# A change to a kernel

A Trainium2 kernel in Tile. Each change is traced through the code before it is run; then its result is given, and at the end why.

## The reference

~~~python
import numpy as np
import jax
import jax.numpy as jnp
def _softmax(x, axis=-1):
    return jax.nn.softmax(x, axis=axis)
def _gelu(x):
    return jax.nn.gelu(x, approximate=True)
def _silu(x):
    return jax.nn.silu(x)
def _sigmoid(x):
    return jax.nn.sigmoid(x)
def _layernorm(x, axis=-1, eps=1e-05):
    m = jnp.mean(x, axis=axis, keepdims=True)
    v = jnp.var(x, axis=axis, keepdims=True)
    return (x - m) / jnp.sqrt(v + eps)
def _scatter_add(tgt, idx, src, axis=0):
    return tgt.at[idx].add(src)
def _segment_sum(src, seg, n):
    return jax.ops.segment_sum(src, seg, n)
kernel_name = 'mk_gnn_resnorm_d1_gnn_r8_99b27d'
def setup_inputs(seed: int=0):
    np.random.seed(seed)
    _w = jnp.asarray
    def _rec_inputs():
        import jax
        import jax.numpy as jnp
        _gk = jax.random.key(seed)
        x = -0.0003713 + 1 * jax.random.normal(jax.random.fold_in(_gk, 1), (6250, 128), jnp.float32)
        _s = jax.random.randint(jax.random.fold_in(_gk, 2), (100000,), 0, 6250, jnp.int32)
        _d = jax.random.randint(jax.random.fold_in(_gk, 3), (100000,), 0, 6250, jnp.int32)
        _loop = jnp.arange(6250, dtype=jnp.int32)
        src = jnp.concatenate([_s, _d, _loop])
        dst = jnp.concatenate([_d, _s, _loop])
        _o = jnp.argsort(dst, stable=True)
        src = src[_o]
        dst = dst[_o]
        edge_attr_128 = 5.93493e-05 + 1.00006 * jax.random.normal(jax.random.fold_in(_gk, 11), (206250, 128), jnp.float32)
        return (x, src, dst, edge_attr_128)
    x, src, dst, edge_attr_128 = _rec_inputs()
    def _L0_gnn_setup():
        import jax, jax.numpy as jnp
        import numpy as np
        N_NODES = 12500
        N_EDGES = 75000
        HIDDEN = 128
        key = jax.random.key(seed)
        ks = jax.random.split(key, 12)
        s = 0.05
        x = jax.random.normal(ks[0], (N_NODES, HIDDEN), dtype=jnp.float32)
        edge_index = jax.random.randint(ks[1], (2, N_EDGES), 0, N_NODES, dtype=jnp.int64)
        edge_features = jax.random.normal(ks[2], (N_EDGES, HIDDEN), dtype=jnp.float32)
        global_feat = jax.random.normal(ks[3], (1, HIDDEN), dtype=jnp.float32)
        W_c = jax.random.normal(ks[4], (3 * HIDDEN, HIDDEN), dtype=jnp.float32) * s
        b_c = jnp.zeros((HIDDEN,), dtype=jnp.float32)
        W1 = jax.random.normal(ks[5], (HIDDEN, HIDDEN), dtype=jnp.float32) * s
        b1 = jnp.zeros((HIDDEN,), dtype=jnp.float32)
        W2 = jax.random.normal(ks[6], (HIDDEN, HIDDEN), dtype=jnp.float32) * s
        b2 = jnp.zeros((HIDDEN,), dtype=jnp.float32)
        W3 = jax.random.normal(ks[7], (HIDDEN, HIDDEN), dtype=jnp.float32) * s
        b3 = jnp.zeros((HIDDEN,), dtype=jnp.float32)
        return {'x': x, 'edge_index': edge_index, 'edge_features': edge_features, 'global_feat': global_feat, 'W_c': W_c, 'b_c': b_c, 'W1': W1, 'b1': b1, 'W2': W2, 'b2': b2, 'W3': W3, 'b3': b3}
    _L0_gnn_all = _L0_gnn_setup()
    _L0_gnn_in = {k: v for k, v in _L0_gnn_all.items() if k in ('global_feat', 'W_c', 'b_c', 'W1', 'b1', 'W2', 'b2', 'W3', 'b3')}
    del _L0_gnn_all
    return {'x': x, 'src': src, 'dst': dst, 'edge_attr_128': edge_attr_128, 'L0_gnn_global_feat': _L0_gnn_in['global_feat'], 'L0_gnn_W_c': _L0_gnn_in['W_c'], 'L0_gnn_b_c': _L0_gnn_in['b_c'], 'L0_gnn_W1': _L0_gnn_in['W1'], 'L0_gnn_b1': _L0_gnn_in['b1'], 'L0_gnn_W2': _L0_gnn_in['W2'], 'L0_gnn_b2': _L0_gnn_in['b2'], 'L0_gnn_W3': _L0_gnn_in['W3'], 'L0_gnn_b3': _L0_gnn_in['b3']}
def reference(x, src, dst, edge_attr_128, L0_gnn_global_feat, L0_gnn_W_c, L0_gnn_b_c, L0_gnn_W1, L0_gnn_b1, L0_gnn_W2, L0_gnn_b2, L0_gnn_W3, L0_gnn_b3):
    import jax
    import jax.numpy as jnp
    def _L0_gnn_ref(x, edge_index, edge_features, global_feat, W_c, b_c, W1, b1, W2, b2, W3, b3):
        import jax, jax.numpy as jnp
        import numpy as np
        N_NODES = 12500
        N_EDGES = 75000
        HIDDEN = 128
        n = x.shape[0]
        row = edge_index[0]
        edge_aggr = jnp.zeros((n, HIDDEN), dtype=x.dtype).at[row].add(edge_features)
        reps = n // global_feat.shape[0]
        global_expand = jnp.repeat(global_feat, reps, axis=0)
        combined = jnp.concatenate([x, edge_aggr, global_expand], axis=-1) @ W_c + b_c
        h = jax.nn.softplus(combined @ W1 + b1)
        h = jax.nn.softplus(h @ W2 + b2)
        return h @ W3 + b3
    edge_index = jnp.stack([src, dst])
    x = _layernorm(x + _L0_gnn_ref(x, edge_index, edge_attr_128, L0_gnn_global_feat, L0_gnn_W_c, L0_gnn_b_c, L0_gnn_W1, L0_gnn_b1, L0_gnn_W2, L0_gnn_b2, L0_gnn_W3, L0_gnn_b3), axis=-1)
    return x
_drawn_inputs = setup_inputs
def setup_inputs(seed=0):
    import zlib
    import numpy as np
    out = dict(_drawn_inputs(seed))
    spreads = {'L0_gnn_b_c': (0.0, 0.8),
     'L0_gnn_b1': (0.0, 0.8),
     'L0_gnn_b2': (0.0, 0.303),
     'L0_gnn_b3': (0.0, 0.1)}
    factors = {}
    for name, (base, spread) in spreads.items():
        noise = np.random.default_rng([zlib.crc32(name.encode()), seed]).standard_normal(out[name].shape)
        drawn = base * np.exp(spread * noise) if base else spread * noise
        out[name] = jnp.asarray(drawn.astype(out[name].dtype))
    for name, factor in factors.items():
        out[name] = (out[name] * factor).astype(out[name].dtype)
    return out
~~~

## The kernel

This version passes the check below. Parts that the changes do not touch are left out, as marked.

~~~python
from contextlib import ExitStack
import concourse.bass as bass
import concourse.tile as tile
from concourse import mybir
from concourse._compat import with_exitstack
F32 = mybir.dt.float32
BF16 = mybir.dt.bfloat16
F16 = mybir.dt.float16
I32 = mybir.dt.int32
I16 = mybir.dt.int16
U8 = mybir.dt.uint8
AF = mybir.ActivationFunctionType
ALU = mybir.AluOpType
DVE = mybir.EngineType.DVE
PSUM = bass.MemoryType.PSUM
# ... lines 16 to 30 stand in the diff
PAIRS = 3
THREE = 3
MARK = 1024
# ... lines 34 to 46 stand in the diff
FIRST = 24.0
# ... lines 48 to 54 stand in the diff
SPAN = 48
SUMS = 2
# ... lines 57 to 79 left out
):
    nc = tc.nc
    N, D = x.shape
    E = edge_attr.shape[0]
    assert D == P and E >= P
    NB = -(-N // BL)
    TB = sum(GROUPS)
    NC = 2 * TB
    assert NB <= SB and NB % 2 == 0
    KB = QUAD * SB
# ... lines 90 to 94 left out
    W = D + 1
    groups = []
    s0 = 0
    for pairs in GROUPS:
        groups.append((s0, s0 + pairs))
        s0 += pairs
    G = len(groups)
# ... lines 102 to 127 stand in the diff
    dram = ctx.enter_context(tc.tile_pool(name="dram", bufs=1, space=bass.MemoryType.DRAM))
    iota_f = const.tile([P, BL + 1], F32, name="iota_f")
# ... lines 130 to 132 left out
    ident = const.tile([P, P], F32, name="ident")
    ident_h = const.tile([P, P], BF16, name="ident_h")
# ... lines 135 to 154 left out
    rows_by = dram.tile([ROWS_ALL, ROW], F32, name="rows_by")
# ... lines 156 to 158 left out
        for _ in range(2):
# ... lines 160 to 162 left out
    def sync_dma(out, in_):
        return nc.sync.dma_start(out, in_).ins
    def blocks_of(w):
        return [(lo, hi, r) for lo, hi, r in ((0, w // P, P), (w // P, -(-w // P), w % P)) if lo < hi]
    def node_rows_of(pool, n0, n, bufs, load=sync_dma):
        t = pool.tile([P, 4, D], F32, name="x_sb", bufs=bufs)
        for lo, hi, r in blocks_of(n):
            m0 = n0 + lo * P
# ... lines 171 to 177 stand in the diff
        return ps.tile([P, 4 * P], F32, name="sorted", bufs=BANKS)
    def small_bank():
        return ps.tile([P, 4, P], F32, name="small", bufs=2)
    with ExitStack() as phase:
        rows_p = phase.enter_context(tc.tile_pool(name="rows", bufs=ROWS))
        sort_p = phase.enter_context(tc.tile_pool(name="sort", bufs=5))
        pairs_in = phase.enter_context(tc.tile_pool(name="pairs_in", bufs=2))
        per = phase.enter_context(tc.tile_pool(name="per", bufs=2))
        keep = phase.enter_context(tc.tile_pool(name="keep", bufs=1))
# ... lines 187 to 209 left out
        pair_i = keep.tile([PN, NC], I32, name="pair_i")
        pair_block = keep.tile([PN, NC], BF16, name="pair_block")
        pair_low = pair_i.bitcast(F32)
# ... lines 213 to 228 stand in the diff
        quad_of = keep.tile([KB, QUAD], F32, name="quad_of")
        twice = keep.tile([P, P], F32, name="twice")
        half_p = keep.tile([P, 1], F32, name="half_p")
        def scratch(name):
            return per.tile([P, 4 * P], F32, name=name, bufs=1)
# ... lines 234 to 265 left out
        def apart(ins, mine, others, keep=()):
            for other in others:
                tc.declare_no_dep(ins, group=other, keep=keep, reason="no two edges have one position, "
                                  "and what is read or filled is apart from what is scattered")
# ... lines 270 to 294 stand in the diff
                while part:
                    b, lo, hi = part[0]
# ... lines 297 to 303 stand in the diff
        slots_done, pairs_done = set(), set()
        def positions(g):
            s0, s1 = groups[g]
            steps = []
            sets = range(0, 2 * (s1 - s0), STEP)
            quads = 2 * (s1 - s0) // QUAD
# ... lines 310 to 313 left out
            got = {}
            own = {}
            def opened():
# ... lines 317 to 325 stand in the diff
            steps.append(opened)
            in_set, small_of = {}, {}
# ... lines 328 to 338 left out
            def counted(ts):
                small = whole(small_bank())
                small_of["counts", ts] = small
                for t in ts:
                    for q in range(per_set(t)):
                        k = t // QUAD + q - ts[0] // QUAD
                        nc.tensor.matmul(
                            small[:KB, k:k + SPAN],
                            in_set[t][:, q * QUAD:(q + 1) * QUAD].rearrange("p t b -> p (t b)"),
# ... lines 348 to 388 stand in the diff
                spread_of[t] = spread
                nc.vector.scalar_tensor_tensor(
                    spread, iota_ps[:KB, :KB].unsqueeze(1).to_broadcast([KB, per_set(t), KB]),
                    part_f[:KB],
                    own["starts"][:, 0, q0:q0 + per_set(t)].unsqueeze(2).to_broadcast([KB, per_set(t), KB]),
                    op0=ALU.is_equal, op1=ALU.mult)
            def ranked(t):
                small_of[t] = whole(small_bank())
                pr = small_of[t][:PN, :size(t) * NB]
                spread = spread_of.pop(t)
                nc.tensor.matmul(pr, rank_h, in_set.pop(t)[:, :, :NB], start=True, stop=False)
                for q in range(per_set(t)):
                    nc.tensor.matmul(
                        pr[:, q * QUAD * NB:(q + 1) * QUAD * NB], ones_h[:KB, :PN],
                        spread[:, q].rearrange("k (t b) -> k t b", b=SB)[:, :, :NB],
                        start=False, stop=(q == per_set(t) - 1))
            def slot_set(t):
                nc.vector.tensor_reduce(
                    slot_of[g][:PN, t:t + size(t)],
                    small_of.pop(t)[:PN, :size(t) * NB].rearrange("p (t b) -> p t b", b=NB),
                    axis=mybir.AxisListType.X, op=ALU.max)
                slots_done.update((g, t + c) for c in range(size(t)))
# ... lines 411 to 420 stand in the diff
                total = per.tile([KB, 2, Q_MAX], F32, name="total", bufs=2)
                here = own["earlier"][:, :, :quads]
                for k in range(2):
                    nc.vector.tensor_tensor_scan(total[:, k, :quads], enough[:, :quads],
                                                 small[:, 2 * k], totalled[k], op0=ALU.min, op1=ALU.add)
# ... lines 426 to 449 stand in the diff
                def flagged(value, than, op):
                    nonlocal flag
                    v.tensor_scalar(most_of[:, flag:flag + 1], value, than, None, op0=op)
                    flag += 1
                if g == G - 1:
                    flagged(total[:, 0, quads - 1:quads], bucket_of[:, 6:7], ALU.is_gt)
                    flagged(total[:, 1, quads - 1:quads], MIXED * P + 0.5, ALU.is_gt)
                flag = 6 * g + 2
                much = per.tile([KB, 6], F32, name="much")
                v.tensor_reduce(much[:, 0:1], own["starts"][:, 1, :quads],
                                axis=mybir.AxisListType.X, op=ALU.max)
                flagged(much[:, 0:1], P - 0.5, ALU.is_gt)
                over = per.tile([KB, 2, Q_MAX], F32, name="over", bufs=1)[:, :, :quads]
                v.tensor_sub(over, total[:, :, :quads], awaited[:, :, :quads])
                v.tensor_reduce(much[:, 1:3], over, axis=mybir.AxisListType.X, op=ALU.min)
                v.tensor_reduce(much[:, 3:4], over[:, 0], axis=mybir.AxisListType.X, op=ALU.max)
                for k in range(2):
                    v.tensor_scalar(much[:, 4 + k:5 + k], awaited[:, k, 0:1], float(2 * s0 // QUAD),
                                    None, op0=ALU.mult)
                v.tensor_sub(much[:, 1:3], much[:, 1:3], much[:, 4:6])
                v.tensor_sub(much[:, 3:4], much[:, 3:4], much[:, 4:5])
                for k in range(2):
# ... lines 472 to 493 stand in the diff
                        far[:, k:k + 1], None, op0=ALU.mult)
                got["jump"] = jump
# ... lines 496 to 504 left out
            def paired(t):
                q0, past = t // QUAD, spread_of.pop(("pair", t))
                ts = batch_of[t]
# ... lines 508 to 516 left out
            def pair_set2(ts):
# ... lines 518 to 526 left out
                for h in range(2):
                    rows = slice(64 * h, 64 * h + 64)
                    nc.vector.tensor_scalar(pair_of[g][rows, t // 2:(t + n) // 2],
                                            two[rows, :, h], 0.0, None, op0=ALU.max)
# ... lines 531 to 537 stand in the diff
                lanes.setdefault(k, []).extend(todo)
            nb = -(-len(sets) // BATCH)
# ... lines 540 to 542 left out
            base = 0
            for ts in batches:
                n = len(ts)
# ... lines 546 to 558 stand in the diff
            at_step(end + 1 + 2 * APART, (0, goals))
            end += 1 + 3 * APART
# ... lines 561 to 566 left out
            for k in range(max(lanes) + 1):
                steps.append(lambda todo=sorted(lanes.get(k, []), key=lambda e: e[0]): [
                    step() for _, step in todo])
# ... lines 570 to 629 stand in the diff
                    late = scattered[max(0, col // 2 - LANES):col // 2] if col // 2 > awaits[0] else []
                    awaits[0] = max(awaits[0], col // 2)
                    for one in late:
# ... lines 633 to 644 stand in the diff
                hots_of[n] = hot
                q = a
# ... lines 647 to 653 stand in the diff
                        hot[:, q - a:q - a + m],
                        chunks[j][:, lo:hi + 1:step, D:W].to_broadcast([P, m, BL]),
                        iota_ps.unsqueeze(1).to_broadcast([P, m, BL]), op=ALU.is_equal)
                    q += m
# ... lines 658 to 664 stand in the diff
                        add()
                    parts_of[v] = ps.tile([P, 2, BL], F32, name="part", bufs=SUMS)
                    met[v] = []
                part = parts_of[v]
                for q in range(a, e):
                    b = all_of[q][1]
# ... lines 671 to 686 stand in the diff
                begun.update(new)
                for bs, to in ((new, True), ([b for b in got if b not in new], False)):
# ... lines 689 to 701 stand in the diff
                while opened < j or (opened + 1 < len(loads) and opened + 1 <= j + AHEAD - 1
# ... lines 703 to 783 left out
            two = rows_p.tile([P, LOAD_COLS, W], F32, name="rows")
# ... lines 785 to 874 left out
        def tables():
            v = nc.vector
            def cmp(out, in_, s, op, op1=None, s1=None):
                v.tensor_scalar(out, in_, s, s1, op0=op, **({"op1": op1} if op1 else {}))
            part = part_f[:KB]
# ... lines 880 to 886 left out
            cmp(at[:, 4:5], at[:, 0:1], -float(SB), ALU.mult)
# ... lines 888 to 924 stand in the diff
            v = nc.vector
            def cmp(out, in_, s, op, op1=None, s1=None):
# ... lines 927 to 946 stand in the diff
            cmp(twice[:, :64], iota_f[:, :64], 2.0, ALU.mult)
# ... lines 948 to 957 left out
        with tc.manual_schedule(engines={ET.PE, ET.DVE, ET.Activation, ET.SP}):
            nc.scalar.add_instruction(mybir.InstLoadActFuncSet(
                name=nc.get_next_instruction_name(), act_func_set_id=TABLES))
# ... lines 961 to 967 stand in the diff
            for pairs in pair_sets:
# ... lines 969 to 1057 left out
        assert sum(len(p) for p in parts) == len(tiles)
# ... lines 1059 to 1177 left out
    slow = ctx.enter_context(tc.tile_pool(name="slow", bufs=1))
# ... lines 1179 to 1243 left out
def kernel(**inputs):
# ... lines 1245 to 1249 left out
    for name in _INS:
        a = np.ascontiguousarray(inputs[name])
        arrays[f"in_{name}"] = a
        args.append(nc.dram_tensor(f"in_{name}", a.shape, mybir.dt.from_np(a.dtype),
                                   kind="ExternalInput").ap())
    args.append(nc.dram_tensor("out_0", inputs["x"].shape, F32, kind="ExternalOutput").ap())
# ... lines 1256 to 1259 left out
~~~

## The check

Each version is built for the chip and then run in the instruction-level simulator with its race detector on. The run must end, and the outputs must be finite and agree with the reference within bounds. A version can fail by a data race, a semaphore race, a deadlock, NaN or inf, wrong values, a read of memory that it has not written, or a refusal by the build. The simulator fills memory that was never written with NaN and refuses most reads of bytes that still belong to an earlier tile. Tile gives a tile its slot at its first write; tiles of one tag take their slots in the order in which the code first writes them, while other ready work may be reordered; a deadlock over slots is found when the kernel is built. The race detector takes semaphore waits and drains, with what follows from them, as order. Queue order serves between TensorE's matmuls and transposes, except in the row-tile case below; on another engine it does not order a compute instruction's write after an earlier compute instruction's read, whatever the distance. It also counts as data races, when nothing orders them, two engines on one PSUM bank and 32-partition quadrant, reads included; two matmuls from different row tiles of one tiling mode into one bank and quadrant; and two Pool instructions in which different Q7 cores both read or both write the same 16 partitions, the cores being counted from each operand's start partition. A wait on an engine's compute instruction covers its earlier compute instructions. Most reads of SBUF or PSUM bytes last written under another tensor's name are refused, padding included.

## Change 1, to the kernel above

~~~diff
--- before.py
+++ after.py
@@ -16,15 +16,17 @@
 P = 128
 BL = 196
 EPS = 1e-5
-GROUPS = (26, 74, 124, 138, 138, 138, 138, 138)
-ROOM, MIXED = 53, 4
-ROWS_PER, MIXED_PER = 3.5386, 0.2486
-ROWS_SD, MIXED_SD = 1.985, 0.432
-LEAST = 4.2
+GROUPS = (26, 74, 122, 124, 124, 126, 126, 124)
+ROOM, MIXED = 46, 8
+ROOMS = (46, 40, 46)
+ROWS_PER = (3.3126, 2.8437, 3.3282)
+MIXED_PER = 0.5
+ROWS_SD, MIXED_SD = 2.016, 0.5
+LEAST, LEAST_MIXED = 3.9, 3.6
 ABOVE = 1200.0
-TARGETS = (1, 4, 9, 15, 21, 27, 33, 38, 42, 45, 47)
+TARGETS = (1, 4, 8, 13, 18, 23, 28, 32, 34, 35)
 LOAD_COLS = 16
-PN = 113
+PN = 122
 STEP = 16
 QUAD = 4
 SB = 32
@@ -34,13 +36,13 @@
 FAR = float(1 << 15)
 SPLIT = 112
 SOONER = 9
-LOAD_CHUNKS = 12
-AHEAD = 4
+LOAD_CHUNKS = 8
+AHEAD = 6
 FILL = 3
 ROW = 136
 SETS = 6
 FILL_BUCKETS = 4
-FILLS, FILLED_BY = (8.0, 150.0), 124
+FILLS, FILLED_BY = (8.0, 340.0), 300
 HALF = 4
 SCATTER = 1.3
 LOADED, CODED, COMPARED, GATHERED, SETTLED = 36.0, 21.0, 17.5, 14.0, 10.5
@@ -48,7 +50,7 @@
 SHARE = 2
 PREP, LAG = 0.85, 11.0
 TOGETHER, BEHIND = 2, 1
-MATCHED, MULTIPLIED, RATE = 7.0, 1.5, 0.58
+MATCHED, MULTIPLIED, RATE = 9.0, 1.5, 0.58
 NODES = (3, 6)
 APART = 3
 BATCH = 4
@@ -102,26 +104,25 @@
     B_MAX = max(GROUPS)
     Q_MAX = 2 * B_MAX // QUAD
     assert Q_MAX <= 128
-    SUPER = 2 * (ROOM + MIXED)
-    ROWS_ALL = NB // 2 * SUPER * P
-    full = (N - (NB - 1) * BL) / BL
-    share = [1.0] * (NB - 1) + [full]
+    STRIDE = ROOM + 2 * MIXED
+    ROWS_ALL = NB * STRIDE * P
+    kind = [0] + [1] * (NB - 2) + [2]
+    rooms = [ROOMS[of] for of in kind]
     def below(g):
         n = 2 * groups[g][1]
-        return LEAST * ROWS_SD * n ** 0.5, LEAST * MIXED_SD * n ** 0.5
+        return LEAST * ROWS_SD * n ** 0.5, LEAST_MIXED * MIXED_SD * n ** 0.5
     def group_of(col):
         return next(g for g in range(G) if col <= 2 * groups[g][1])
     def sure(b, col):
         if col >= NC:
             return rooms[b]
-        return max(0, int((share[b] * ROWS_PER * col - below(group_of(col))[0] - 2) // P))
+        return max(0, int((ROWS_PER[kind[b]] * col - below(group_of(col))[0] - 2) // P))
     def sure_mixed(col):
         if col >= NC:
             return MIXED
         return max(0, int((MIXED_PER * col - below(group_of(col))[1] - 2) // P))
     def first_chunk(b, mixed=False):
-        return b // 2 * SUPER + (ROOM if mixed else b % 2 * (ROOM + 2 * MIXED))
-    rooms = [ROOM] * (NB - 1) + [ROOM - round((1 - full) * ROWS_PER * NC / P)]
+        return b * STRIDE - (2 * MIXED if mixed else 0)
     def used(col):
         return PN if col < NF else PN - 1
     const = ctx.enter_context(tc.tile_pool(name="const", bufs=1))
@@ -171,7 +172,7 @@
             load(t[:r, lo:hi, :],
                  x[m0:m0 + (hi - lo) * r, :].rearrange("(b p) d -> p b d", p=r))
         return t
-    sums_p = ctx.enter_context(tc.tile_pool(name="chunks", bufs=4))
+    sums_p = ctx.enter_context(tc.tile_pool(name="chunks", bufs=AHEAD))
     hots = ctx.enter_context(tc.tile_pool(name="hots", bufs=4))
     ps = ctx.enter_context(tc.tile_pool(name="ps", bufs=1, space=PSUM))
     def bank():
@@ -213,16 +214,12 @@
         dump = keep.tile([P, 1], F32, name="dump")
         by_slot = keep.tile([P, P], F32, name="by_slot")
         rank_h = keep.tile([PN, PN], BF16, name="rank_h")
-        unit_h = keep.tile([KB, KB], BF16, name="unit_h")
         lower_h = keep.tile([KB, KB], BF16, name="lower_h")
         same_h = keep.tile([KB, KB], BF16, name="same_h")
         earlier_h = keep.tile([KB, KB], BF16, name="earlier_h")
-        differ_h = keep.tile([KB, KB], BF16, name="differ_h")
+        through_h = keep.tile([KB, KB], BF16, name="through_h")
         lower_or_all_h = keep.tile([KB, KB], BF16, name="lower_or_all_h")
         before_f = keep.tile([KB, KB], F32, name="before_f")
-        after_f = keep.tile([KB, KB], F32, name="after_f")
-        unmixed_f = keep.tile([KB, KB], F32, name="unmixed_f")
-        mixed_f = keep.tile([KB, KB], F32, name="mixed_f")
         bucket_of = keep.tile([KB, 7], F32, name="bucket_of")
         enough = keep.tile([KB, Q_MAX], F32, name="enough")
         awaited = keep.tile([KB, 2, Q_MAX], F32, name="awaited")
@@ -270,25 +267,23 @@
             tc.add_to_no_dep_group(mine, ins)
         def fill_rows():
             todo = []
-            def some(b, n, step, lo, hi):
+            def some(b, n, lo, hi):
                 k = hi - lo
-                rows = rows_by.rearrange("(s j) c -> s j c", j=SUPER * P)[
-                    b:b + n * step:step, lo * P:hi * P, :] if n > 1 else rows_by[
-                    (b * SUPER + lo) * P:(b * SUPER + hi) * P, :].unsqueeze(0)
+                rows = rows_by.rearrange("(s j) c -> s j c", j=STRIDE * P)[
+                    b:b + n, lo * P:hi * P, :]
                 ins = sync_dma(rows.rearrange("b (p k) c -> p b (k c)", k=k),
                                fill[:, :k * ROW].unsqueeze(1).to_broadcast([P, n, k * ROW]))
                 apart(ins, "direct", ["scatter"])
                 fills.append(ins)
             parts = []
-            for h in range(3):
+            for h in range(2):
                 spans = []
-                for k in range(NB // 2):
-                    b = 2 * k + h % 2
-                    lo, hi = (sure(b, NC - 1), rooms[b]) if h < 2 else (2 * sure_mixed(NC - 1), 2 * MIXED)
-                    at = (0, ROOM + 2 * MIXED, ROOM)[h]
+                for b in range(NB - h):
+                    lo, hi = ((sure(b, NC - 1), rooms[b]),
+                              (ROOM + 2 * sure_mixed(NC - 1), STRIDE))[h]
                     n = -(-(hi - lo) // FILL)
-                    cuts = [at + lo + (hi - lo) * c // n for c in range(n + 1)]
-                    spans.append([(k, *c) for c in zip(cuts, cuts[1:])])
+                    cuts = [lo + (hi - lo) * c // n for c in range(n + 1)]
+                    spans.append([(b, *c) for c in zip(cuts, cuts[1:])])
                 for c in range(max(map(len, spans))):
                     parts.append([of[c] for of in spans if c < len(of)])
             for part in parts:
@@ -297,7 +292,7 @@
                     n = 1
                     while n < min(FILL_BUCKETS, len(part)) and part[n] == (b + n, lo, hi):
                         n += 1
-                    todo.append(lambda b=b, n=n, lo=lo, hi=hi: some(b, n, 1, lo, hi))
+                    todo.append(lambda b=b, n=n, lo=lo, hi=hi: some(b, n, lo, hi))
                     del part[:n]
             return todo
         slot_of, pair_of, totalled = {}, {}, [0.0, 0.0]
@@ -317,9 +312,8 @@
                 if sets:
                     slot_of[g] = per.tile([P, 2 * B_MAX], F32, name="slot", bufs=3)
                     pair_of[g] = per.tile([P, B_MAX], I32, name="pair", bufs=3)
-                    own["odd"] = per.tile([KB, Q_MAX], BF16, name="odd", bufs=1)
+                    own["odd"] = per.tile([KB, 2, Q_MAX], BF16, name="odd", bufs=1)
                     own["evens"] = per.tile([KB, Q_MAX], BF16, name="evens", bufs=1)
-                    own["mixed"] = per.tile([KB, Q_MAX], BF16, name="mixed", bufs=1)
                     own["alone"] = per.tile([KB, Q_MAX], BF16, name="alone", bufs=1)
                     own["starts"] = per.tile([KB, 2, Q_MAX], F32, name="starts", bufs=2)
                     own["earlier"] = per.tile([KB, 2, Q_MAX], F32, name="earlier", bufs=1)
@@ -348,41 +342,37 @@
                             ones_h[:PN, :SPAN], start=True, stop=True)
             def quads_of(ts):
                 return slice(ts[0] // QUAD, ts[-1] // QUAD + per_set(ts[-1]))
-            def odd_set(ts):
-                at = quads_of(ts)
-                n = at.stop - at.start
-                odd_i = per.tile([KB, BATCH * STEP // QUAD], I32, name="odd_i")[:, :n]
-                nc.vector.tensor_copy(odd_i, small_of["counts", ts][:KB, :n])
-                nc.vector.tensor_scalar(odd_i, odd_i, 1, None, op0=ALU.bitwise_and)
-                nc.vector.tensor_copy(own["odd"][:, at], odd_i)
-            def differed(ts):
-                at = quads_of(ts)
-                nc.tensor.matmul(small_of["counts", ts][:KB, P:P + at.stop - at.start], differ_h,
-                                 own["odd"][:, at], start=True, stop=True)
             def even_set(ts):
                 at = quads_of(ts)
                 n = at.stop - at.start
-                small = small_of["counts", ts][:KB]
-                count, differ = small[:, :n], small[:, P:P + n]
-                nc.vector.scalar_tensor_tensor(own["mixed"][:, at], differ, 0.0, own["odd"][:, at],
-                                               op0=ALU.is_equal, op1=ALU.mult)
-                nc.vector.tensor_scalar(own["evens"][:, at], differ, 1.0, None, op0=ALU.is_equal)
-                nc.vector.tensor_add(own["evens"][:, at], own["evens"][:, at], count)
-                nc.vector.tensor_sub(own["alone"][:, at], own["evens"][:, at], own["mixed"][:, at])
+                nc.vector.tensor_scalar(own["evens"][:, at], small_of["counts", ts][:KB, :n],
+                                        1.0, None, op0=ALU.max)
             def evened(ts):
                 at = quads_of(ts)
                 n = at.stop - at.start
-                for k, by in enumerate((lower_h, lower_or_all_h)):
-                    nc.tensor.matmul(small_of["counts", ts][:KB, (2 + k) * P:(2 + k) * P + n], by,
+                for k, by in enumerate((lower_h, through_h, lower_or_all_h)):
+                    nc.tensor.matmul(small_of["counts", ts][:KB, (1 + k) * P:(1 + k) * P + n], by,
                                      own["evens"][:, at], start=True, stop=True)
             def started(ts):
                 at = quads_of(ts)
                 n = at.stop - at.start
-                small = small_of.pop(("counts", ts))[:KB, 2 * P:].rearrange("k (a q) -> k a q", a=2)
-                nc.vector.tensor_scalar(own["starts"][:, 0, at], small[:, 0, :n], 0.0, None,
+                small = small_of["counts", ts][:KB].rearrange("k (a q) -> k a q", a=4)
+                nc.vector.tensor_scalar(own["starts"][:, 0, at], small[:, 1, :n], 0.0, None,
                                         op0=ALU.add)
-                nc.vector.tensor_scalar(own["starts"][:, 1, at], small[:, 1, :n], -1.0, None,
+                nc.vector.tensor_scalar(own["starts"][:, 1, at], small[:, 3, :n], -1.0, None,
                                         op0=ALU.add)
+            def odd_set(ts):
+                at = quads_of(ts)
+                n = at.stop - at.start
+                small = small_of.pop(("counts", ts))[:KB].rearrange("k (a q) -> k a q", a=4)
+                odd_i = per.tile([KB, 2, BATCH * STEP // QUAD], I32, name="odd_i")[:, :, :n]
+                odd, alone = own["odd"][:, :, at], own["alone"][:, at]
+                nc.vector.tensor_copy(odd_i, small[:, 1:3, :n])
+                nc.vector.tensor_scalar(odd_i, odd_i, 1, None, op0=ALU.bitwise_and)
+                nc.vector.tensor_copy(odd, odd_i)
+                nc.vector.scalar_tensor_tensor(alone, odd[:, 1], bucket_of[:, 1:2], own["evens"][:, at],
+                                               op0=ALU.mult, op1=ALU.add)
+                nc.vector.tensor_sub(alone, alone, odd[:, 0])
             def rank_set(t):
                 q0 = t // QUAD
                 spread = pairs_in.tile([KB, STEP // QUAD, P], BF16, name="spread", bufs=3)[:, :per_set(t), :KB]
@@ -411,10 +401,10 @@
             def all_sets():
                 small = whole(small_bank())
                 small_of["all"] = small
-                for k, of in enumerate(("alone", "mixed")):
+                for k, of in enumerate((own["alone"], own["odd"][:, 0])):
                     for n, by in enumerate((same_h, earlier_h)):
                         c = (2 * k + n) * P
-                        nc.tensor.matmul(small[:KB, c:c + quads], by, own[of][:, :quads],
+                        nc.tensor.matmul(small[:KB, c:c + quads], by, of[:, :quads],
                                          start=True, stop=True)
             def all_sets2():
                 small = small_of.pop("all")[:KB].rearrange("k (a q) -> k a q", a=4)[:, :, :quads]
@@ -426,24 +416,25 @@
                     totalled[k] = total[:, k, quads - 1:quads]
                     nc.vector.tensor_sub(here[:, k], total[:, k, :quads], small[:, 2 * k])
                     nc.vector.tensor_add(here[:, k], here[:, k], small[:, 2 * k + 1])
-                starts, mixed = own["starts"][:, 0, :quads], own["mixed"][:, :quads]
+                starts, mixed = own["starts"][:, 0, :quads], own["odd"][:, 0, :quads]
+                base = per.tile([KB, 1], F32, name="base")
+                nc.vector.tensor_scalar(base, bucket_of[:, 0:1], -float(P * mixed_drift), None,
+                                        op0=ALU.mult)
                 nc.vector.scalar_tensor_tensor(here[:, 0], here[:, 0], -float(P * drift), starts,
                                                op0=ALU.add, op1=ALU.subtract)
-                nc.vector.scalar_tensor_tensor(here[:, 0], mixed, bucket_of[:, 1:2], here[:, 0],
-                                               op0=ALU.mult, op1=ALU.add)
+                nc.vector.tensor_sub(here[:, 0], here[:, 0], mixed)
                 nc.vector.scalar_tensor_tensor(here[:, 1], here[:, 1], 2.0, starts,
                                                op0=ALU.mult, op1=ALU.subtract)
-                nc.vector.scalar_tensor_tensor(here[:, 1], here[:, 1], -float(P * mixed_drift), mixed,
+                nc.vector.scalar_tensor_tensor(here[:, 1], here[:, 1], base, mixed,
                                                op0=ALU.add, op1=ALU.add)
                 own["total"] = total
             def goals():
                 goal = whole(small_bank())
                 small_of["goals"] = goal
                 here = own["earlier"]
-                for k, (by, of) in enumerate(((before_f, mixed_f), (after_f, unmixed_f))):
-                    for n, m in enumerate((by, of)):
-                        nc.tensor.matmul(goal[:KB, k * P:k * P + quads], m, here[:, n, :quads],
-                                         start=(n == 0), stop=(n == 1))
+                for n, m in enumerate((before_f, ident[:KB, :KB])):
+                    nc.tensor.matmul(goal[:KB, :quads], m, here[:, n, :quads],
+                                     start=(n == 0), stop=(n == 1))
             def all_sets3():
                 total, v = own["total"], nc.vector
                 flag = 6 * g
@@ -472,22 +463,20 @@
                     flagged(much[:, 1 + k:2 + k], -below(g)[k], ALU.is_lt)
                 flagged(much[:, 3:4], ABOVE, ALU.is_gt)
             def goals3():
-                by = small_of.pop("goals")[:KB].rearrange("k (a q) -> k a q", a=4)
+                by = small_of.pop("goals")[:KB, :quads]
+                here = own["earlier"][:, :, :quads]
+                nc.vector.tensor_sub(here[:, 0], here[:, 0], here[:, 1])
                 jump = per.tile([KB, Q_MAX, 2, 2 * QUAD], F16, name="jump", bufs=1)
                 far = per.tile([KB, 2], F32, name="far")
                 nc.vector.scalar_tensor_tensor(
                     far[:, 0:1], bucket_of[:, 0:1], float(ROOM + mixed_drift - drift),
                     bucket_of[:, 2:3], op0=ALU.mult, op1=ALU.add)
-                nc.vector.scalar_tensor_tensor(
-                    far[:, 1:2], bucket_of[:, 0:1], float(2 * MIXED + drift - mixed_drift),
-                    bucket_of[:, 4:5], op0=ALU.mult, op1=ALU.add)
-                nc.vector.scalar_tensor_tensor(
-                    far[:, 1:2], bucket_of[:, 3:4], float(drift), far[:, 1:2],
-                    op0=ALU.mult, op1=ALU.add)
-                for k in range(2):
+                nc.vector.tensor_scalar(far[:, 1:2], bucket_of[:, 0:1], float(2 * MIXED - mixed_drift),
+                                        float(drift), op0=ALU.mult, op1=ALU.add)
+                for k, goal in enumerate((by, here[:, 0])):
                     nc.vector.tensor_tensor(
                         jump[:, :quads, k, :QUAD],
-                        by[:, k, :quads].unsqueeze(2).to_broadcast([KB, quads, QUAD]),
+                        goal.unsqueeze(2).to_broadcast([KB, quads, QUAD]),
                         quad_of.unsqueeze(1).to_broadcast([KB, quads, QUAD]), op=ALU.mult)
                     nc.vector.tensor_scalar(
                         jump[:, :quads, k, QUAD:], quad_of.unsqueeze(1).to_broadcast([KB, quads, QUAD]),
@@ -531,7 +520,7 @@
                 pairs_done.update((g, t // 2 + c) for c in range(n // 2))
             if not sets:
                 return steps
-            drift, mixed_drift = (round(per_col * 2 * s0 / P) for per_col in (ROWS_PER, 2 * MIXED_PER))
+            drift, mixed_drift = (round(per_col * 2 * s0 / P) for per_col in (ROWS_PER[1], 2 * MIXED_PER))
             spread_of = {}
             lanes = {}
             def at_step(k, *todo):
@@ -546,13 +535,13 @@
                 gap = 4 * n - 1
                 for k, t in enumerate(ts):
                     at_step(base + 4 * k, (6, lambda t=t: count_set(t)))
-                    at_step(base + gap + 5 * APART + 5 * k, (2, lambda t=t: rank_set(t)))
-                    at_step(base + gap + 6 * APART + 5 * k, (1, lambda t=t: ranked(t)))
-                    at_step(base + gap + 7 * APART + 5 * k, (0, lambda t=t: slot_set(t)))
-                for k, step in enumerate((counted, odd_set, differed, even_set, evened, started)):
+                    at_step(base + gap + 4 * APART + 5 * k, (2, lambda t=t: rank_set(t)))
+                    at_step(base + gap + 5 * APART + 5 * k, (1, lambda t=t: ranked(t)))
+                    at_step(base + gap + 6 * APART + 5 * k, (0, lambda t=t: slot_set(t)))
+                for k, step in enumerate((counted, even_set, evened, started, odd_set)):
                     at_step(base + gap + APART * k, (-k, lambda step=step, ts=ts: step(ts)))
                 base += 8 * n
-                end = base - 8 * n + gap + 5 * APART
+                end = base - 8 * n + gap + 4 * APART
             at_step(end + 1, (-1, all_sets))
             at_step(end + 1 + APART, (0, all_sets2))
             at_step(end + 2 + APART, (1, all_sets3))
@@ -570,60 +559,83 @@
             return steps
         summed = {"to": 0}
         def visits():
-            found = []
-            for k in range(NB // 2):
-                done, mixed_done = {2 * k: 0, 2 * k + 1: 0}, 0
-                for v in range(len(TARGETS)):
-                    if v < len(TARGETS) - 1:
-                        to = TARGETS[v] + k * (TARGETS[v + 1] - TARGETS[v]) * 2 // NB
-                        col = next(c for c in range(QUAD, NC, QUAD) if sure(0, c) >= to)
-                    else:
-                        col = NC
-                    of = []
-                    for b in (2 * k, 2 * k + 1):
-                        a = [(0, b, j) for j in range(done[b], max(done[b], sure(b, col)))]
-                        if b % 2 == 0:
-                            a += [(1 + h, b + h, j) for h in range(2)
-                                  for j in range(mixed_done, sure_mixed(col))]
-                        done[b] = max(done[b], sure(b, col))
-                        of.append(a)
-                    mixed_done = max(mixed_done, sure_mixed(col))
-                    if any(of):
-                        found.append((col, k, of))
-                assert done == {2 * k: rooms[2 * k], 2 * k + 1: rooms[2 * k + 1]} and mixed_done == MIXED
+            found, done, mixed_done = [], [0] * NB, [0] * NB
+            def visit(order, col, b0, b1):
+                of = []
+                for b in (b0, b1):
+                    if b is None:
+                        continue
+                    if b == b1 and b0 is not None:
+                        to = sure_mixed(col)
+                        for h in range(2):
+                            of += [(1 + h, b - 1 + h, j) for j in range(mixed_done[b], to)]
+                        mixed_done[b] = max(mixed_done[b], to)
+                    to = max(done[b], sure(b, col))
+                    of += [(0, b, j) for j in range(done[b], to)]
+                    done[b] = to
+                if of:
+                    found.append((col, order, b0, b1, of))
+            for v in range(len(TARGETS) - 1):
+                for k in range(NB // 2 + v % 2):
+                    to = TARGETS[v] + k * (TARGETS[v + 1] - TARGETS[v]) * 2 // NB
+                    col = next(c for c in range(QUAD, NC, QUAD) if sure(1, c) >= min(to, TARGETS[-1]))
+                    b = 2 * k - v % 2
+                    visit(k, col, b if b >= 0 else None, b + 1 if b + 1 < NB else None)
+            for b in range(0, NB, 2):
+                visit(2 * b, NC, b, b + 1)
+                if b + 2 < NB:
+                    of = [(1 + h, b + 1 + h, j) for h in range(2)
+                          for j in range(mixed_done[b + 2], MIXED)]
+                    mixed_done[b + 2] = MIXED
+                    found.append((NC, 2 * b + 1, b + 1, b + 2, of))
+            assert done == rooms and mixed_done[1:] == [MIXED] * (NB - 1)
             return sorted(found, key=lambda e: e[:2])
         def sum_steps():
-            loads, units_of = [], []
-            for v, (col, k, of) in enumerate(visits()):
-                for h, all_of in enumerate(of):
-                    if not all_of:
+            loads, units_of, in_visit = [], [], {}
+            for v, (col, order, b0, b1, all_of) in enumerate(visits()):
+                in_visit[v] = [b for _, b, _ in all_of]
+                mine = [[]]
+                runs = []
+                for item in all_of:
+                    if runs and (runs[-1][-1][0] > 0) == (item[0] > 0) and (item[0] or runs[-1][-1][1] == item[1]):
+                        runs[-1].append(item)
+                    else:
+                        runs.append([item])
+                for run in runs:
+                    while run:
+                        free = LOAD_CHUNKS - len(mine[-1])
+                        if len(run) <= free:
+                            mine[-1] += run
+                            break
+                        if run[0][0] == 0 and free > 1:
+                            mine[-1] += run[:free]
+                            run = run[free:]
+                        mine.append([])
+                for of in mine:
+                    if not of:
                         continue
-                    assert len(all_of) <= LOAD_CHUNKS
-                    n = -(-len(all_of) // HALF)
-                    cuts = [len(all_of) * c // n for c in range(n + 1)]
+                    n = -(-len(of) // HALF)
+                    cuts = [len(of) * c // n for c in range(n + 1)]
                     for a, e in zip(cuts, cuts[1:]):
                         units_of.append((len(loads), a, e))
-                    loads.append((v, col, k, h, all_of))
-            in_visit = {}
-            for j, (v, _, _, _, all_of) in enumerate(loads):
-                in_visit.setdefault(v, []).extend(b for _, b, _ in all_of)
+                    loads.append((v, col, order, of))
             last_unit = {}
             for n, (j, _, _) in enumerate(units_of):
                 last_unit[j] = n
+            base_of = {v: min(bs) for v, bs in in_visit.items()}
             chunks, hots_of, parts_of, met, begun = {}, {}, {}, {}, set()
             awaits = [0]
             def load(j):
-                v, col, k, h, all_of = loads[j]
+                v, col, _, all_of = loads[j]
                 t = sums_p.tile([P, LOAD_CHUNKS, ROW], F32, name="chunks")
                 chunks[j] = t
-                plain = [c for of, _, c in all_of if of == 0]
-                mixed = [c for of, _, c in all_of if of == 1]
                 assert len(scattered) >= col // 2
-                at = []
-                if plain:
-                    at.append((0, len(plain), first_chunk(2 * k + h) + plain[0]))
-                if mixed:
-                    at.append((len(plain), 2 * len(mixed), first_chunk(2 * k, True) + 2 * mixed[0]))
+                at, q = [], 0
+                while q < len(all_of):
+                    of, b, c = all_of[q]
+                    n = sum((o > 0) == (of > 0) and (of > 0 or x == b) for o, x, _ in all_of)
+                    at.append((q, n, first_chunk(b + 1, True) + 2 * c if of else first_chunk(b) + c))
+                    q += n
                 for a, n, r in at:
                     ins = sync_dma(t[:, a:a + n].rearrange("p j c -> p (j c)"),
                                    rows_by[r * P:(r + n) * P, :].rearrange("(p j) c -> p (j c)", p=P))
@@ -633,12 +645,12 @@
                         tc.add_manual_dep(ins, one.name, SYNC, reason="every row is there")
                     apart(ins, "direct", ["scatter"], late)
             def place_in(j, q):
-                all_of = loads[j][4]
+                all_of = loads[j][3]
                 of, _, c = all_of[q]
                 if not of:
                     return q
-                plain = sum(o == 0 for o, _, _ in all_of)
-                return plain + 2 * (c - min(x for o, _, x in all_of if o)) + of - 1
+                mixed = [x for x, (o, _, _) in enumerate(all_of) if o]
+                return mixed[0] + 2 * (c - all_of[mixed[0]][2]) + of - 1
             def match(n):
                 j, a, e = units_of[n]
                 hot = hots.tile([P, HALF, BL], F32, name="hot")
@@ -647,7 +659,7 @@
                 while q < e:
                     lo = hi = place_in(j, q)
                     step, m = 1, 1
-                    while q + m < e and (m == 1 < place_in(j, q + 1) - lo + 1 or place_in(j, q + m) == hi + step):
+                    while q + m < e and place_in(j, q + m) > hi and (m == 1 or place_in(j, q + m) == hi + step):
                         step, hi = place_in(j, q + m) - hi, place_in(j, q + m)
                         m += 1
                     nc.vector.tensor_tensor(
@@ -658,7 +670,7 @@
             pending = []
             def product(n):
                 j, a, e = units_of[n]
-                v, col, k, h, all_of = loads[j]
+                v, col, order, all_of = loads[j]
                 t, hot = chunks[j], hots_of.pop(n)
                 if v not in parts_of:
                     while len(pending) > SUMS - 1:
@@ -671,16 +683,16 @@
                     first = b not in met[v]
                     met[v].append(b)
                     last = met[v].count(b) == in_visit[v].count(b)
-                    nc.tensor.matmul(part[:, b % 2, :], t[:, place_in(j, q), :D], hot[:, q - a],
+                    nc.tensor.matmul(part[:, b - base_of[v], :], t[:, place_in(j, q), :D], hot[:, q - a],
                                      start=first, stop=last)
                 if n == last_unit[j]:
                     del chunks[j]
                 if len(met[v]) == len(in_visit[v]):
-                    pending.append((v, k, col, n))
+                    pending.append((v, order, col, n))
                 if pending and n >= pending[0][3] + BEHIND:
                     add()
             def add():
-                v, k, col, _ = pending.pop(0)
+                v, order, col, _ = pending.pop(0)
                 part = parts_of.pop(v)
                 got = sorted(set(met.pop(v)))
                 new = [b for b in got if b not in begun]
@@ -689,13 +701,13 @@
                     if not bs:
                         continue
                     here = sums_t[:, bs[0] * BL:(bs[-1] + 1) * BL]
-                    of = part[:, bs[0] % 2:bs[-1] % 2 + 1].rearrange("p b n -> p (b n)")
+                    of = part[:, bs[0] - base_of[v]:bs[-1] - base_of[v] + 1].rearrange("p b n -> p (b n)")
                     if to:
                         nc.vector.tensor_copy(here, of)
                     else:
                         nc.vector.tensor_add(here, here, of)
                 if col == NC:
-                    summed["to"] = (2 * k + 2) * BL
+                    summed["to"] = (NB if got[-1] == NB - 1 else got[-1]) * BL
             found, load_at, match_at, product_at, freed, at = [], {}, [], {}, {}, 0.0
             opened = -1
             for n, (j, a, e) in enumerate(units_of):
@@ -888,37 +900,21 @@
             v.tensor_add(at[:, 4:5], at[:, 4:5], part)
             quad, bucket = at[:, 0:1], at[:, 4:5]
             flat = scratch("first")
-            q_row, b_row, odd_row = (flat[:, 128 * k:128 * k + KB] for k in range(3))
+            q_row, b_row = (flat[:, 128 * k:128 * k + KB] for k in range(2))
             wide = scratch("second")
             q_same, b_same, later, earlier = (wide[:KB, 128 * k:128 * k + KB] for k in range(4))
-            odd_i = per.tile([KB, 1], I32, name="odd_i1", bufs=1)
-            odd = at[:, 5:6]
-            v.tensor_copy(odd_i, part)
-            v.tensor_scalar(odd_i, odd_i, 1, None, op0=ALU.bitwise_and)
-            v.tensor_copy(odd, odd_i)
-            v.memset(odd_row, 0.0)
-            v.memset(odd_row[:, 1::2], 1.0)
             for q in range(QUAD):
                 v.memset(q_row[:, q * SB:(q + 1) * SB], float(q))
                 v.tensor_copy(b_row[:, q * SB:(q + 1) * SB], iota_f[:, :SB])
-            cmp(unit_h, iota_f[:KB, :KB], part, ALU.is_equal)
             cmp(q_same, q_row[:KB], quad, ALU.is_equal)
             cmp(b_same, b_row[:KB], bucket, ALU.is_equal)
             v.tensor_copy(same_h, b_same)
             cmp(later, iota_f[:KB, :KB], part, ALU.is_gt)
             v.tensor_mul(lower_h, q_same, later)
             v.tensor_mul(earlier_h, b_same, later)
+            v.tensor_add(through_h, lower_h, ident_h[:KB, :KB])
             cmp(later, b_row[:KB], bucket, ALU.subtract, ALU.is_equal, 1.0)
-            v.tensor_mul(later, later, q_same)
-            v.scalar_tensor_tensor(before_f, later, -1.0, odd_row[:KB], op0=ALU.mult, op1=ALU.mult)
-            v.tensor_sub(after_f, ident[:KB, :KB], later)
-            v.tensor_sub(after_f, after_f, before_f)
-            cmp(earlier, b_row[:KB], bucket, ALU.subtract, ALU.is_equal, -1.0)
-            v.scalar_tensor_tensor(earlier, earlier, odd, q_same, op0=ALU.mult, op1=ALU.mult)
-            v.tensor_sub(earlier, before_f, earlier)
-            v.tensor_add(differ_h, earlier, unit_h)
-            cmp(mixed_f, ident[:KB, :KB], odd, ALU.mult)
-            cmp(unmixed_f, mixed_f, -1.0, ALU.mult)
+            v.scalar_tensor_tensor(before_f, later, -1.0, q_same, op0=ALU.mult, op1=ALU.mult)
             v.scalar_tensor_tensor(earlier, b_row[:KB], 0.0, q_same, op0=ALU.is_equal, op1=ALU.mult)
             v.tensor_add(lower_or_all_h, lower_h, earlier)
         def more_tables():
@@ -927,20 +923,21 @@
                 v.tensor_scalar(out, in_, s, s1, op0=op, **({"op1": op1} if op1 else {}))
             at = bucket_at["at"]
             quad, bucket = at[:, 0:1], at[:, 4:5]
-            v.tensor_copy(bucket_of[:, 0:1], at[:, 5:6])
-            cmp(bucket_of[:, 1:2], at[:, 5:6], -1.0, ALU.mult)
-            cmp(bucket_of[:, 3:4], bucket, 0.0, ALU.is_equal)
-            cmp(bucket_of[:, 2:3], bucket_of[:, 3:4], FAR, ALU.mult)
-            v.tensor_add(bucket_of[:, 4:5], bucket_of[:, 3:4], at[:, 5:6])
-            cmp(bucket_of[:, 4:5], bucket_of[:, 4:5], -float(ROOM), ALU.mult, ALU.add, float(ROOM))
-            cmp(bucket_of[:, 5:6], bucket, NB - 1.5, ALU.is_gt)
-            cmp(bucket_of[:, 6:7], bucket_of[:, 5:6], float((rooms[-1] - ROOM) * P), ALU.mult,
-                ALU.add, ROOM * P + 0.5)
-            cmp(bucket_of[:, 5:6], bucket_of[:, 5:6], QUAD * ROWS_PER * (full - 1.0), ALU.mult,
-                ALU.add, QUAD * ROWS_PER)
+            first, nz, last = bucket_of[:, 3:4], bucket_of[:, 0:1], at[:, 5:6]
+            cmp(first, bucket, 0.5, ALU.is_lt)
+            cmp(nz, bucket, 0.5, ALU.is_gt)
+            cmp(last, bucket, NB - 1.5, ALU.is_gt)
+            cmp(bucket_of[:, 1:2], last, 2.0, ALU.mult, ALU.add, -1.0)
+            cmp(bucket_of[:, 2:3], first, FAR, ALU.mult)
+            for to, plain, of in ((4, QUAD * ROWS_PER[1], [QUAD * (r - ROWS_PER[1]) for r in ROWS_PER]),
+                                  (6, ROOMS[1] * P + 0.5, [float((r - ROOMS[1]) * P) for r in ROOMS])):
+                to = bucket_of[:, to:to + 1]
+                cmp(to, first, of[0], ALU.mult, ALU.add, plain)
+                v.scalar_tensor_tensor(to, last, of[2], to, op0=ALU.mult, op1=ALU.add)
+            cmp(bucket_of[:, 5:6], nz, QUAD * MIXED_PER, ALU.mult)
             v.memset(enough, float(2 * ROOM * P))
-            cmp(awaited[:, 0], iota_f[:KB, 1:Q_MAX + 1], bucket_of[:, 5:6], ALU.mult)
-            cmp(awaited[:, 1], iota_f[:KB, 1:Q_MAX + 1], QUAD * MIXED_PER, ALU.mult)
+            for k in range(2):
+                cmp(awaited[:, k], iota_f[:KB, 1:Q_MAX + 1], bucket_of[:, 4 + k:5 + k], ALU.mult)
             cmp(quad_of, iota_f[:KB, :QUAD], quad, ALU.is_equal, ALU.mult, 0.5)
             cmp(half_p, part_f, 63.5, ALU.is_gt, ALU.mult, -64.0)
             v.tensor_add(half_p, half_p, part_f)
@@ -961,7 +958,8 @@
             nc.gpsimd.memset(fill, -1.0)
             nc.vector.memset(pair_i[96:PN, NF:], 0)
             by_part = src[:E0].rearrange("(p t) -> p t", p=PN - 1)
-            sync_dma(pair_i[:PN - 1], by_part)
+            for p0, p1 in ((0, SPLIT), (SPLIT, PN - 1)):
+                sync_dma(pair_i[p0:p1], by_part[p0:p1])
             sync_dma(pair_i[PN - 1:PN, :NF], src[E0:].rearrange("(o t) -> o t", o=1))
             shared()
             nc.vector.tensor_scalar(dump, part_f, PN - 1.5, float(NB), op0=ALU.is_gt, op1=ALU.mult)
~~~

### Trace

1. Hunks in order.
- Constants: GROUPS, ROOM/MIXED/ROOMS, rates, TARGETS, PN 113 to 122, LOAD_CHUNKS 12 to 8, AHEAD 4 to 6.
- Layout: `STRIDE`, `kind`, `rooms`, `sure`, `first_chunk`, which set the rows of `rows_by`.
- Pool "chunks": bufs 4 to AHEAD.
- Tables: `unit_h`, `differ_h`, `after_f`, `mixed_f`, `unmixed_f` go; `through_h` comes.
- `fill_rows`: slices of `rows_by`.
- Per quad: `odd` becomes [KB,2,Q_MAX]; `even_set`, `evened`, `started`, `odd_set` use one "small" bank.
- `all_sets`, `all_sets2`, `goals`, `goals3`: totals and jumps, new tile "base".
- Steps: four APART stages before ranking, not five.
- `visits`, `sum_steps`, `match`, `product`, `add`: overlapping bucket pairs, PSUM "part".
- `tables`, `more_tables`: `bucket_of` columns.
- The load of `pair_i` is split at 112.

2. Sizes. The pairs sum to 846, so NC = 1692. 121·1692 = 204732 leaves 1518 edges for partition 121, and 122·1692 = 206424 covers 206250. Every group has an even number of pairs, so quads are whole; Q_MAX = 63. "chunks" was 4·12·136·4 = 26112 bytes and is 6·8·136·4 = 26112. The removed tables exceed the added ones. No space fault shows.

3. Load of `pair_i`. The memset on 96:122 precedes DMAs to 0:112, 112:121 and 121. The DMAs cover disjoint partitions, and Tile orders each overlap with the memset. It closes.

4. "small" banks. For n = 4, base 0: counted 15, even 18, evened 21, started 24, odd_set 27; ranked at 30, 35, 40, 45, released at 33, 38, 43, 48. The next batch counts at 47. Two banks are held at most by these steps. Columns are counts 0:16 with spill to 63, then 128, 256 and 384 on. `odd_set` pops after its reads; its key -4 sorts ahead of `rank_set`. It closes.

5. Could a mixed run never fit a load? `mine.append([])` would loop for ever on a mixed run above 8. The last early visits: v = 8 asks for sure ≥ 34, col 1648, sure_mixed = (824 - 74 - 2)//128 = 5; v = 7 asks for ≥ 32, col 1556, also 5. The final visits take 3 chunks, 6 items. Middle visits take at most a few. No endless loop.

6. Does a second start=True in the "part" bank destroy an open sum? The Trainium skill (PSUM page) states that `first_mm` clears bits over the whole bank and quadrants. Items of a visit run plain b0, mixed h=0 (b0), mixed h=1 (b1), plain b1. Every b0 product is finished before b1 starts, and `b - base_of[v]` is 0 or 1. The NC visits with only mixed items keep the same order. It closes.

7. `match`. Plain 0,1,2 then mixed 3,5,4,6: the first run is 0..3, then 5 alone because 4 is not above it, then 4 and 6 with step 2, then a plain 7. Slices have m entries. In `load`, a mixed block has an even n, so row parity equals chunk parity. Correct.

8. Fill. sure(1, 1691) = (4808.7 - 323 - 2)//128 = 35, so 35..40 is filled; first and last 41..46; mixed 58..62. Rows below those limits rely on being scattered.

9. Algebra. `evens = max(count, 1)`; `odd[0]` is the parity of the start, `odd[1]` of the end. `alone = evens - odd_end - odd_start`, and for the last bucket `+ odd_end`, since 2·1 - 1 = +1. A last bucket that ends odd is thus given one more plain row, completing its final pair. The bases: jump 0 is here1[m] - here0[m-1] plus ROOM + mixed_drift - drift, jump 1 is here0 - here1 plus 2·MIXED - mixed_drift + drift, matching the stride layout. `before_f` no longer has the odd mask and fits this.

10. Where does each jump begin? `here[:,1] = 2M - start + mixed` puts slot start-1 of an odd start at mixed row 2M. Jump 0 must then apply to the pair with 2p = start-1, and not to 2p = start-2 of an even start. Its threshold is `starts[:,1]`, lower sum minus 1. The comparing lines are left out, but any comparison that serves the mixed pairs must hold at 2p = threshold.

11. For bucket 0, `lower_or_all_h` sums the whole column, so that threshold is all-1, and jump 0 holds FAR (`bucket_of[:, 2:3]`). This sends the pairs beyond the end away. What if all is odd? Before the change `differ == 1` padded the odd bucket of each two, so all was always even, and 2p = all-1 never occurred. Now all = 122 (or 121) plus the number of empty buckets. A bucket has a mean of 122·196/6250 = 3.83 entries, is empty with chance about 2 percent, and a column has about 0.7 empty ones. Roughly a third of the columns in the full part have odd all, and more than half where 121 rows are used.

12. Example: all = 123. The last pair is slots 122 and 123, 2p = 122 = all-1. The same comparison that starts a mixed pair at start-1 starts FAR here. The final pair, holding bucket 31's last slot, is thrown away, although `alone` counted two rows for it. The next quad's base moves past these two rows.

13. Who else writes them? The fill of bucket 31 begins at chunk 41; the holes lie throughout chunks 0 to 40. No scatter names them. `load` reads whole chunks and `product` multiplies all 128 columns of features; NaN times a zero hot entry stays NaN. The flags test totals, not missing rows, so they do not catch it.

14. Remaining places. `through_h` reads `ident_h`, whose writer is left out. `at[:, 5:6]` is written in `more_tables` before its reads. F16 jumps other than FAR stay below 2048 in half units, since bucket 0 drifts at most about 677 plus a group's 830. `base` is a legal [KB,1] F32 scalar.

15. Forecast. Races, slots and PSUM flags close. The weighing fault is the odd column total against threshold all-1: unwritten rows of `rows_by` are read as NaN in bucket 31 and spread through the sums. The residual doubt is the unprinted comparison.

Verdict before the run: it produces NaN or inf (chance of passing: 40 in 100).

### Result

The version produced NaN or inf.

~~~text
NonfiniteError: rows_by_87 has 14416 nan elements, 27.604166666666668%
~~~

## Trying a fix

Steps 11 to 13 found it. The read of `rows_by_87` covers 384 rows of 136; 14416 NaNs are 106 rows, or 53 discarded pairs, likely bucket 31's first three chunks. Bucket 0's FAR threshold must be the column total, with the `much` limit shifted equally.

~~~diff
--- before.py
+++ after.py
@@ -360,10 +360,10 @@
                 nc.vector.tensor_scalar(own["starts"][:, 0, at], small[:, 1, :n], 0.0, None,
                                         op0=ALU.add)
-                nc.vector.tensor_scalar(own["starts"][:, 1, at], small[:, 3, :n], -1.0, None,
-                                        op0=ALU.add)
             def odd_set(ts):
                 at = quads_of(ts)
                 n = at.stop - at.start
                 small = small_of.pop(("counts", ts))[:KB].rearrange("k (a q) -> k a q", a=4)
+                nc.vector.tensor_scalar(own["starts"][:, 1, at], small[:, 3, :n], bucket_of[:, 0:1], None,
+                                        op0=ALU.subtract)
                 odd_i = per.tile([KB, 2, BATCH * STEP // QUAD], I32, name="odd_i")[:, :, :n]
                 odd, alone = own["odd"][:, :, at], own["alone"][:, at]
@@ -450,5 +450,5 @@
                 v.tensor_reduce(much[:, 0:1], own["starts"][:, 1, :quads],
                                 axis=mybir.AxisListType.X, op=ALU.max)
-                flagged(much[:, 0:1], P - 0.5, ALU.is_gt)
+                flagged(much[:, 0:1], P + 0.5, ALU.is_gt)
                 over = per.tile([KB, 2, Q_MAX], F32, name="over", bufs=1)[:, :, :quads]
                 v.tensor_sub(over, total[:, :, :quads], awaited[:, :, :quads])
~~~

Bucket 0 now keeps the whole total, so a total of 123 leaves the pair at 122 in place and FAR begins at 124; other buckets still subtract 1. The limit still admits totals up to 128. `odd_set` already reads `bucket_of`, and `all_sets3` follows it. Remaining risks are the unprinted comparison, an earlier reader of the threshold, and a race or flag that the NaN hid. A pass is more likely than not. Chance of passing: 77 in 100.

The patched version passed the check.

The run bears out the threshold, and with it the reading of the comparison, whose lines are left out; the patched version was not run on a chip. The patch cures the fault and gives up no part of the change; apart from bucket 0's value, the write of `starts[:, 1]` only moves into `odd_set`. "must be the column total" is too strict: by that reading of the comparison, total minus one half would serve too. The hunk on `much` was not tested alone.

## Why change 1 failed

An end marker has to lie above the start of the last real pair and not above the next pair's start. The rule comes from the code's arithmetic; the NaN filling is the simulator's. Before the change, the padding by `differ` kept totals even, so all-1 fell between pair starts. A chip would be harmed: by the code, any edge in a discarded pair is lost and stale rows are read instead (not run).

The trace in hindsight. The forecast was right, and by the real cause. Steps 11 and 12 decided it. One detail of step 4 is false: `odd_set` pops the bank's entry before its reads, not after them. That is harmless, because the pop only removes a Python dictionary entry. Recounted: 846 pairs, NC 1692, about 0.7 empty buckets a column, odd totals in about 37 percent of 122-row columns and 62 percent of 121-row ones, fill of bucket 31 from chunk 41. Steps 10 to 12 rested on the left-out comparison; the pass of the patched version, which moves only bucket 0's threshold and the limit that goes with it, bears their reading out. Step 13's spread through the sums was not reached: the message names `rows_by` itself.

To carry over. When a change replaces padding that kept a total even, test every threshold built from that total with an odd value, above all an end marker that shares a "minus one" meant for other entries.
